# A change to a kernel

A Trainium2 kernel in Tile. Each change is traced through the code before it is run; then its result is given, and at the end why.

## The inputs

From the reference program:

~~~python
kernel_name = 'mk_pixart_seq_d2_seqx_r4_0e4c78'
~~~

The reference program's inputs, by name, type and shape:

~~~text
x: float32 [4, 512, 256]
cond_1024: float32 [4, 256]
ctx_1024: float32 [4, 64, 256]
mask_BxS2_bf0: bool [4, 64]
L0_xcond_ada_w: float32 [256, 1536]
L0_xcond_ada_b: float32 [1536]
L0_xcond_qkv_w: float32 [256, 768]
L0_xcond_qkv_b: float32 [768]
L0_xcond_sa_proj_w: float32 [256, 256]
L0_xcond_sa_proj_b: float32 [256]
L0_xcond_q_w: float32 [256, 256]
L0_xcond_q_b: float32 [256]
L0_xcond_kv_w: float32 [256, 512]
L0_xcond_kv_b: float32 [512]
L0_xcond_ca_proj_w: float32 [256, 256]
L0_xcond_ca_proj_b: float32 [256]
L0_xcond_fc1_w: float32 [256, 1024]
L0_xcond_fc1_b: float32 [1024]
L0_xcond_fc2_w: float32 [1024, 256]
L0_xcond_fc2_b: float32 [256]
L1_xcond_W_mod: float32 [256, 1536]
L1_xcond_b_mod: float32 [1536]
L1_xcond_W_qkv: float32 [256, 768]
L1_xcond_b_qkv: float32 [768]
L1_xcond_W_proj: float32 [256, 256]
L1_xcond_b_proj: float32 [256]
L1_xcond_W_qc: float32 [256, 256]
L1_xcond_b_qc: float32 [256]
L1_xcond_W_kvc: float32 [256, 512]
L1_xcond_b_kvc: float32 [512]
L1_xcond_W_cproj: float32 [256, 256]
L1_xcond_b_cproj: float32 [256]
L1_xcond_W_mlp1: float32 [256, 1024]
L1_xcond_b_mlp1: float32 [1024]
L1_xcond_W_mlp2: float32 [1024, 256]
L1_xcond_b_mlp2: float32 [256]
~~~

## The kernel

This version passes the check below. Lines that stand in the diff are not repeated here, as marked.

~~~python
from contextlib import ExitStack, nullcontext
import concourse.bass as bass
import concourse.tile as tile
from concourse import mybir
from concourse.masks import make_identity
from concourse._compat import with_exitstack
F32 = mybir.dt.float32
F32R = mybir.dt.float32r
I32 = mybir.dt.int32
AF = mybir.ActivationFunctionType
ALU = mybir.AluOpType
AX = mybir.AxisListType
PSUM = bass.MemoryType.PSUM
B, N, D, S, DF = 4, 512, 256, 64, 1024
NT = N // 128
EPS = 1e-6
SCALE = 0.25
BIG = 1e30
def rowb(ap, n=128):
    return ap.unsqueeze(0).broadcast_to([n, ap.shape[-1]])
def raw(ap):
    return ap.bitcast(F32)
class Stream:
    def __init__(self, gen, ahead=None):
        self.gen, self.used, self.done, self.ahead = gen, 0.0, False, ahead
    def step(self):
        try:
            with self.ahead() if self.ahead else nullcontext():
                self.used += next(self.gen) or 1.0
        except StopIteration:
            self.done = True
def side_by_side(*streams):
    live = [[s, s.used, q, r] for s, q, r in streams if not s.done]
    while live:
        e = min(live, key=lambda e: (e[0].used - e[1]) / (e[2] * e[3]))
        s, start, quota, _ = e
        if s.used - start >= quota - 1e-6:
            live.remove(e)
            continue
        s.step()
        if s.done:
            live.remove(e)
def run(gen):
    for _ in gen:
        pass
@with_exitstack
def tile_pixart2(ctx: ExitStack, tc: tile.TileContext, a: dict, out: bass.AP):
    nc = tc.nc
    pe, dve, act, pool, sp = nc.tensor, nc.vector, nc.scalar, nc.gpsimd, nc.sync
    const = ctx.enter_context(tc.tile_pool(name="const", bufs=1))
    wts = ctx.enter_context(tc.tile_pool(name="wts", bufs=1))
    work = ctx.enter_context(tc.tile_pool(name="work", bufs=2))
    psum = ctx.enter_context(tc.tile_pool(name="psum", bufs=2, space=PSUM))
    dram = ctx.enter_context(tc.tile_pool(name="dram", bufs=2, space=bass.MemoryType.DRAM))
    def bank(name, tag):
        return psum.tile([128, 512], F32, name=name, tag=tag, bufs=2 if tag in ("S", "ST") else 1)
# ... lines 57 to 64 stand in the diff
    condT = const.tile([128, 2, B], F32, name="condT")
    siluT = const.tile([128, 2, B], F32, name="siluT")
    one1 = const.tile([1, 128], F32R, name="one1")
    keep = const.tile([128, B], F32, name="keep")
    pair = const.tile([128, 32], F32, name="pair")
    pool.memset(pair, 0.0)
    for u in range(2):
        pool.memset(pair[64 * u:64 * u + 64, 16 * u:16 * u + 16], 1.0)
    mrow = const.tile([1, B * S], F32R, name="mrow")
    Qs = [const.tile([128, 2, 512], F32R, name=f"Qs{i}") for i in range(NQ)]
    Ks = [const.tile([128, 2, 512], F32R, name=f"Ks{i}") for i in range(NQ)]
    Kd = [dram.tile([128, 2, 2, B * S], F32, name=f"Kd{l}", bufs=1) for l in range(2)]
    Vd = [dram.tile([B, 128, 8, 32], F32, name=f"Vd{l}", bufs=1) for l in range(2)]
    L0 = dict(pre="L0_xcond_", mod="ada_w", modb="ada_b", qkv="qkv_w", qkvb="qkv_b", sp="sa_proj_w", spb="sa_proj_b",
              q="q_w", qb="q_b", kv="kv_w", kvb="kv_b", cp="ca_proj_w", cpb="ca_proj_b",
              f1="fc1_w", f1b="fc1_b", f2="fc2_w", f2b="fc2_b", lnctx=False, mask=True, gelu=AF.Gelu)
    L1 = dict(pre="L1_xcond_", mod="W_mod", modb="b_mod", qkv="W_qkv", qkvb="b_qkv", sp="W_proj", spb="b_proj",
              q="W_qc", qb="b_qc", kv="W_kvc", kvb="b_kvc", cp="W_cproj", cpb="b_cproj",
              f1="W_mlp1", f1b="b_mlp1", f2="W_mlp2", f2b="b_mlp2", lnctx=True, mask=False, gelu=AF.Gelu_apprx_tanh)
    LAY = (L0, L1)
    def inp(l, k):
        return a[LAY[l]["pre"] + LAY[l][k]]
    latest = []
    def split_into(wh, wl, src, ncol, nm, tag):
        nk = wh.shape[1]
        if ncol <= 256:
            pieces = [(slice(c, c + 2), slice(0, ncol)) for c in range(0, nk, 2)]
        else:
            pieces = [(slice(c, c + 1), slice(f, min(ncol, f + 512))) for f in range(0, ncol, 512) for c in range(nk)]
        for i, (cs, fs) in enumerate(pieces):
            shape = [cs.stop - cs.start, fs.stop - fs.start]
            stg = work.tile([128] + shape, F32, name=f"stg{nm}{i}", tag=tag, bufs=TB[tag])
            sp.dma_start(out=stg, in_=src[:, cs, fs])
            dve.tensor_copy(wh[:, cs, fs], stg)
            pool.tensor_tensor(wl[:, cs, fs], stg, raw(wh[:, cs, fs]), ALU.subtract)
            yield
    def load_split(l, key, nk, ncol, tag):
        wh = wts.tile([128, nk, ncol], F32R, name=f"{key}H{l}", tag=f"{key}H")
        wl = wts.tile([128, nk, ncol], F32R, name=f"{key}L{l}", tag=f"{key}L")
        W[l][key] = wh, wl
        yield from split_into(wh, wl, inp(l, key).rearrange("(c p) f -> p c f", p=128), ncol, f"{key}{l}", tag)
    def load_cols(l, key, n):
        t = wts.tile([128, n], F32, name=f"{key}c{l}", tag=f"{key}c")
        sp.dma_start(out=t, in_=inp(l, key).rearrange("(j p) -> p j", p=128))
        return t
    def load_row(l, key, lo, hi):
        t = wts.tile([128, hi - lo], F32, name=f"{key}r{l}", tag=f"{key}r")
        sp.dma_start(out=t, in_=rowb(inp(l, key)[lo:hi]))
        return t
    W = [dict(m={}), dict(m={})]
    def load_qkv(l, tag):
        W[l]["qkvbc"] = load_cols(l, "qkvb", 6)
# ... lines 117 to 123 stand in the diff
        yield from load_split(l, "q", 2, D, tag)
    def load_cp(l, tag):
        W[l]["cpbr"] = load_row(l, "cpb", 0, D)
        yield from load_split(l, "cp", 2, D, tag)
    def load_f1(l, tag):
# ... lines 129 to 135 stand in the diff
        for i, ((lh, ll), (rh, rl)) in enumerate(zip(lhs, rhs)):
            pe.matmul(out=out, lhsT=lh, rhs=rh, start=start and i == 0, stop=False)
            pe.matmul(out=out, lhsT=lh, rhs=rl, start=False, stop=False)
            pe.matmul(out=out, lhsT=ll, rhs=rh, start=False, stop=stop and i == n - 1)
    def tchunks(T, lo, hi):
        return [(T[:, 0, c, lo:hi], T[:, 1, c, lo:hi]) for c in range(2)]
    def wchunks(w, lo, hi):
        return [(w[0][:, c, lo:hi], w[1][:, c, lo:hi]) for c in range(w[0].shape[1])]
    def mod_cols(l, names):
        w = inp(l, "mod").rearrange("(c p) f -> p c f", p=128)
        m = W[l]["m"]
        if "mb" not in m:
            m["mb"] = load_cols(l, "modb", 12)
        mb = m["mb"]
        for name in names:
            i = dict(sh_a=0, s1_a=1, sh_m=3, s1_m=4)[name]
            wt = work.tile([128, 2, 256], F32, name=f"mw{l}{i}", tag="g1", bufs=TB["g1"])
            sp.dma_start(out=wt, in_=w[:, :, i * 256:(i + 1) * 256])
            t = wts.tile([128, 2, B], F32, name=f"{name}{l}", tag=f"{name}{l}")
            ps = bank(f"modp{l}{i}", "h1")
            for j in range(2):
                for c in range(2):
                    pe.matmul(out=ps[:, j * 4:j * 4 + 4], lhsT=wt[:, c, j * 128:(j + 1) * 128], rhs=siluT[:, c, :],
                              start=c == 0, stop=c == 1)
            for j in range(2):
                if name[1] == "1":
                    dve.tensor_scalar(t[:, j, :], ps[:, j * 4:j * 4 + 4], mb[:, 2 * i + j:2 * i + j + 1], 1.0, ALU.add, ALU.add)
                else:
                    dve.tensor_scalar(t[:, j, :], ps[:, j * 4:j * 4 + 4], mb[:, 2 * i + j:2 * i + j + 1], None, ALU.add)
            m[name] = t
# ... lines 166 to 172 stand in the diff
            for c in range(2):
# ... lines 174 to 182 stand in the diff
        st = work.tile([128, n, 6], F32, name=f"st{nm}", tag="st" + tg)
        mv = work.tile([128, n, 2], F32, name=f"mv{nm}", tag="mv" + tg)
        for t in range(n):
            dve.bn_stats(st[:, t, :], xt[:, t, :])
            dve.bn_aggr(mv[:, t, :], st[:, t, :])
        ve = work.tile([128, n], F32, name=f"ve{nm}", tag="ve" + tg)
        pool.tensor_scalar(ve, mv[:, :, 1], EPS, None, ALU.add)
        rs = work.tile([128, n], F32, name=f"rs{nm}", tag="rs" + tg)
        pool.tensor_tensor(rs, ve, mhalf[:, 0:n], ALU.pow)
        for t in range(n):
            dve.tensor_scalar(out[:, t, :], xt[:, t, :], mv[:, t, 0:1], rs[:, t:t + 1], ALU.subtract, ALU.mult)
    def turn2(ps, rows):
        for c in range(2):
            for t in range(2):
                pe.transpose(ps[:, c * 256 + t * 128:c * 256 + (t + 1) * 128], rows[:, t, c * 128:(c + 1) * 128], ident)
        return ps.rearrange("p (c n) -> p c n", c=2)
    def parts(H, L, y, lo=pool):
        dve.tensor_copy(H, y)
        lo.tensor_tensor(L, y, raw(H), ALU.subtract)
    def modulated(T, at, pt, b, sh, s1, nm, tag, lo=pool):
        y = work.tile([128, 2, 256], F32, name=f"y{nm}", tag=tag, bufs=TB[tag])
        for c in range(2):
            act.activation(y[:, c, :], pt[:, c, :], AF.Identity, bias=sh[:, c, b:b + 1], scale=s1[:, c, b:b + 1])
# ... lines 206 to 212 stand in the diff
            return bank(name, tags[nb[0] % len(tags)])
        l, b, nm = job.l, job.b, f"a{job.n}"
        m = W[l]["m"]
        w, bc = W[l]["qkv"], W[l]["qkvbc"]
        T = work.tile([128, 2, 2, 512], F32R, name=f"T{nm}", tag="T", bufs=1)
        for hf in range(2):
            xn = work.tile([128, 2, D], F32, name=f"xn{nm}{hf}", tag="xp", bufs=TB["xp"])
            ln_rows(xn, x[b][:, 2 * hf:2 * hf + 2, :], 2, f"{nm}{hf}", "p")
            yield 1
            pt = turn2(pbank(f"lnp{nm}{hf}"), xn)
            modulated(T, hf * 256, pt, b, m["sh_a"], m["s1_a"], f"{nm}{hf}", "xp", lo)
            yield 1
        job.qd = dram.tile([256, 3, 512], F32R, name=f"qd{job.n}", tag="qd", bufs=4)
        job.kd = dram.tile([256, 3, 512], F32R, name=f"kd{job.n}", tag="kd", bufs=4)
        Tc = tchunks(T, 0, 512)
        for j in range(2):
            for k, dst in ((0, job.qd), (2, job.kd)):
                un = f"{'qk'[k // 2]}{nm}{j}"
                ps = pbank(f"pr{un}")
                prods(ps, wchunks(w, (k + j) * 128, (k + j + 1) * 128), Tc)
                y = work.tile([128, 512], F32, name=f"y{un}", tag="xp", bufs=TB["xp"])
                act.activation(y, ps, AF.Identity, bias=bc[:, k + j:k + j + 1])
                cmp = work.tile([128, 2, 512], F32R, name=f"cmp{un}", tag="cmp", bufs=NC)
                parts(cmp[:, 0, :], cmp[:, 1, :], y, lo)
                put_rows(dst, cmp, j, k == 0)
                yield 6
        for t2 in range(2):
            ps = pbank(f"vp{nm}{t2}")
            for i in range(2):
                t = 2 * t2 + i
                prods(ps[:, i * 256:(i + 1) * 256], tchunks(T, t * 128, (t + 1) * 128), wchunks(w, 512, 768))
            for i in range(2):
                if 1 < job.n < B:
                    v = work.tile([128, 16, 17], F32, name=f"V{nm}{2 * t2 + i}", tag="xp", bufs=TB["xp"])
                else:
                    v = work.tile([128, 16, 17], F32, name=f"V{nm}{2 * t2 + i}", tag="V", bufs=8)
                pool.memset(v[:, :, 16:17], 1.0)
                r = lambda ap: ap.rearrange("p (h d) -> p h d", d=16)
                dve.tensor_tensor(v[:, :, 0:16], r(ps[:, i * 256:(i + 1) * 256]), r(W[l]["bv"]), ALU.add)
                if 1 < job.n < B:
                    vd = dram.tile([128, 16 * 17], F32, name=f"Vs{nm}{2 * t2 + i}", bufs=1)
                    sp.dma_start(out=vd, in_=v.rearrange("p h d -> p (h d)"))
                    v = vd
                job.V.append(v)
            yield 6
    def put_rows(dst, cmp, j, is_q):
        d = dst[128 * j:128 * j + 128]
        if is_q:
            sp.dma_start(out=raw(d[:, 0:2, :]), in_=raw(cmp))
            sp.dma_start(out=raw(d[:, 2, :]), in_=raw(cmp[:, 0, :]))
        else:
            sp.dma_start(out=raw(d[:, 0:2, :]), in_=raw(cmp[:, 0, :]).unsqueeze(1).broadcast_to([128, 2, 512]))
            sp.dma_start(out=raw(d[:, 2, :]), in_=raw(cmp[:, 1, :]))
    def stack(job, qd):
        n = (4 * job.n + qd) % NQ
        for dst, src in ((Qs[n], job.qd), (Ks[n], job.kd)):
            v = src.rearrange("(q i p r) g n -> q p (r g) i n", q=4, i=2, p=2)
            for par in range(2):
                ins = sp.dma_start(out=raw(dst[64 * par:64 * par + 48, :, :]), in_=raw(v[qd, par])).ins
        latest[:] = [ins]
        job.QK[qd] = (Qs[n], Ks[n])
    def self_pass1(job, qd):
        nm = f"s{job.n}_{qd}"
        Q, K = job.QK[qd]
        mx = work.tile([128, 16], F32, name=f"mx{nm}", tag="mx")
        for i in range(2):
            for qt in range(4):
                for par in range(2):
                    r = 64 * par
                    s = bank(f"S{nm}{i}{par}{qt}", "S")
                    pe.matmul(out=s, lhsT=Q[r:r + 62, i, qt * 128:(qt + 1) * 128], rhs=K[r:r + 62, i, :], start=True, stop=True)
                    k = par * 8 + i * 4 + qt
                    dve.tensor_reduce(mx[:, k:k + 1], s, AX.X, ALU.max, negate=True)
                    yield 1
        mhl = work.tile([128, 2, 2, 8], F32R, name=f"mhl{nm}", tag="mhl")
        mp = mx.rearrange("p (r k) -> p r k", r=2)
        dve.tensor_copy(mhl[:, :, 0, :], mp)
        dve.tensor_tensor(mhl[:, :, 1, :], mp, raw(mhl[:, :, 0, :]), ALU.subtract)
        pm = bank(f"pm{nm}", "S")
        pe.transpose(pm[0:32, 0:128], raw(mhl).rearrange("p r u k -> p (r u k)"), ident)
        mr = work.tile([32, 128], F32R, name=f"mr{nm}", tag="mr", bufs=1)
        act.copy(mr, pm[0:32, 0:128])
        for par in range(2):
            r = 64 * par + 62
            ins = sp.dma_start(out=raw(Q[r:r + 2, :, :]), in_=raw(mr[16 * par:16 * par + 16, :])).ins
        latest[:] = [ins]
        yield 1
    def self_pass2(job, qd):
        nm = f"t{job.n}_{qd}"
        Q, K = job.QK[qd]
        for kt in range(4):
            P = []
            for g in range(4):
                i, par = g // 2, g % 2
                r = 64 * par
                st = bank(f"ST{nm}{kt}{g}", "ST")
                pe.matmul(out=st, lhsT=K[r:r + 64, i, kt * 128:(kt + 1) * 128], rhs=Q[r:r + 64, i, :], start=True, stop=True)
                p = work.tile([128, 512], F32, name=f"P{nm}{kt}{g}", tag="P", bufs=NP)
                e = act.activation(p, st, AF.Exp, scale=SCALE).ins
                P.append(p)
                yield 1
            for g in range(4):
                mm = pe.matmul(out=pv[32 * g:32 * g + 17, :], lhsT=job.V[kt][:, 4 * qd + g, :], rhs=P[g], start=kt == 0, stop=kt == 3).ins
                if g == 0:
                    tc.add_manual_dep(mm, e.name, mybir.DependencyInfo(mybir.DependencyClass.Sync, mybir.DependencyReason.DATA),
                                      reason="side by side")
            yield 4
        oraw = work.tile([128, 512], F32, name=f"or{nm}", tag="oraw", bufs=1)
        act.copy(oraw, pv)
        pt = bank(f"op{nm}", "ST")
        for qt in range(4):
            pe.transpose(pt[:, qt * 128:(qt + 1) * 128], oraw[:, qt * 128:(qt + 1) * 128], ident)
        rl = work.tile([128, 4, 4, 1], F32, name=f"rl{nm}", tag="rl")
        lv = pt.rearrange("p (t g c) -> p t g c", t=4, g=4)
        dve.reciprocal(rl, lv[:, :, :, 16:17])
        ov = job.otok.rearrange("p t (q g d) -> p t q g d", q=4, g=4)
# ... lines 329 to 450 stand in the diff
                yield 2
            if i >= 1:
                turn(units[i - 1])
                yield 1
# ... lines 455 to 477 stand in the diff
            for i in range(2):
# ... lines 479 to 502 stand in the diff
        kt = work.tile([128, 2, 2, 512], F32R, name=f"kvT{l}", tag="G", bufs=1)
# ... lines 504 to 510 stand in the diff
        cv = a["ctx_1024"].rearrange("(i b) s d -> i b s d", b=2)
        for i in range(2):
            for bb in range(2):
# ... lines 514 to 520 stand in the diff
            pd = pt[:, c, :].rearrange("p (b s) -> p b s", b=B)
            for u in range(2):
                act.copy(Td[:, 0, c, :, u, :], pd)
                dve.tensor_tensor(Td[:, 1, c, :, u, :], pd, raw(Td[:, 0, c, :, u, :]), ALU.subtract)
        yield
        tk = [(Td[:, 0, c, :, 0, :], Td[:, 1, c, :, 0, :]) for c in range(2)]
        for j in range(2):
            ps = bank(f"kcp{nm}{j}", "h0")[:, 0:256]
            prods(ps, wchunks(kvw, j * 128, (j + 1) * 128), tk)
            y = work.tile([128, 2, 256], F32, name=f"kcy{nm}{j}", tag="g0", bufs=TB["g0"])
            act.activation(y[:, 0, :], ps, AF.Identity, bias=kvbc[:, j:j + 1])
            kc = work.tile([128, 2, 256], F32R, name=f"kcs{nm}{j}", tag="kc", bufs=1)
            parts(kc[:, 0, :], kc[:, 1, :], y[:, 0, :])
            sp.dma_start(out=Kd[l][:, j], in_=raw(kc))
            yield
        for b in range(B):
            ps = bank(f"vcp{nm}{b}", "h0")
            prods(ps[:, 0:256], [(T[:, 0, c, b * 128:(b + 1) * 128], T[:, 1, c, b * 128:(b + 1) * 128]) for c in range(2)],
                  wchunks(kvw, 256, 512))
            vt = work.tile([128, 8, 32], F32, name=f"vt{nm}{b}", tag="Vc", bufs=1)
            pool.memset(vt, 0.0)
            r = lambda ap: ap.rearrange("p (i u d) -> p i u d", u=2, d=16)
            for u in range(2):
                us = slice(64 * u, 64 * u + 64)
                dve.tensor_tensor(vt[us, :, 16 * u:16 * u + 16], r(ps[us, 0:256])[:, :, u, :], r(bvc[us])[:, :, u, :], ALU.add)
            sp.dma_start(out=Vd[l][b], in_=vt)
            yield
    sp.dma_start(out=x[0], in_=a["x"][0].rearrange("(t p) d -> p t d", p=128))
    for c in range(2):
        sp.dma_start(out=condT[:, c, :], in_=a["cond_1024"][:, c * 128:(c + 1) * 128].rearrange("b p -> p b"))
    act.activation(siluT, condT, AF.Silu)
# ... lines 552 to 558 stand in the diff
    for t, e in zip(Qs + Ks, [dve, dve, pool] * 2):
        e.memset(raw(t), 0.0)
    dve.memset(pv, 0.0)
# ... lines 562 to 568 stand in the diff
    mc = const.tile([128, B], I32, name="mc")
# ... lines 570 to 582 stand in the diff
            sp.dma_start(out=x[b], in_=a["x"][b].rearrange("(t p) d -> p t d", p=128))
            yield
        yield from mod_rows(0)
        yield from load_sp(0, "g1")
        yield from cross_prep(0)
        yield from load_q(0, "g1")
        yield from load_cp(0, "g1")
        yield from mod_cols(0, ("sh_m", "s1_m"))
        yield from load_f1(0, "g1")
        yield from load_f2(0, "g1")
# ... lines 593 to 609 stand in the diff
            beside.append((Stream(prepare(), None), QZ))
        if n == 0:
            early = (c for k in range(1, B) for c in pre(jobs[k], PTAGS))
            beside.append((Stream(early, lead(PP, n)), QE))
        elif n + 1 < B:
            for t in range(4):
                v = work.tile([128, 16, 17], F32, name=f"V{n + 1}_{t}", tag="V", bufs=8)
                sp.dma_start(out=v.rearrange("p h d -> p (h d)"), in_=jobs[n + 1].V[t])
                jobs[n + 1].V[t] = v
        elif n + 1 < NJ:
# ... lines 620 to 648 stand in the diff
def kernel(**inputs):
    import numpy as _np
    import concourse.bacc as _bacc
    import concourse.tile as _tile
    from concourse import mybir as _mybir
    from concourse.bass_utils import run_bass_kernel_spmd as _run
    nc = _bacc.Bacc("TRN2", target_bir_lowering=False, num_devices=1)
    arrays, args = {}, {}
    for name, v in inputs.items():
        v = _np.ascontiguousarray(v)
        if v.dtype.kind == "b":
            wide = _np.zeros(v.shape + (4,), _np.uint8)
            wide[..., 0] = v.view(_np.uint8)
            v = wide.view(_np.int32)[..., 0]
        arrays[f"in_{name}_dram"] = v
        args[name] = nc.dram_tensor(f"in_{name}_dram", v.shape, _mybir.dt.from_np(v.dtype), kind="ExternalInput").ap()
    outs = []
    for i, (shape, dtype) in enumerate(_OUTS):
        dt = _mybir.dt.from_np(_np.dtype(dtype))
        outs.append(nc.dram_tensor(f"out_{i}_dram", shape, dt, kind="ExternalOutput").ap())
    with _tile.TileContext(nc, schedule_with_timeline_sim=True) as tc:
        tile_pixart2(tc, args, outs[0])
    r = _run(nc, [arrays], core_ids=[0])
    return r.results[0]["out_0_dram"]
~~~

## The check

Each version is built for the chip and then run in the instruction-level simulator with its race detector on. The run must end, and the outputs must be finite and agree with the reference within bounds. A version can fail by a data race, a semaphore race, a deadlock, NaN or inf, wrong values, a read of memory that it has not written, or a refusal by the build. The simulator fills memory that was never written with NaN and refuses most reads of bytes that still belong to an earlier tile. Tile gives a tile its slot at its first write; tiles of one tag take their slots in the order in which the code first writes them, while other ready work may be reordered; a deadlock over slots is found when the kernel is built.

## Change 1, to the kernel above

~~~diff
--- before.py
+++ after.py
@@ -57,8 +57,7 @@
     pv = bank("pv", "pv")
     ident = const.tile([128, 128], F32, name="ident")
     make_identity(nc, ident)
-    blk = const.tile([128, 8], F32, name="blk")
-    dve.tensor_reduce(blk, ident.rearrange("p (h r) -> p h r", h=8), AX.X, ALU.add)
+    Kb = const.tile([128, 2, 2, 512], F32R, name="Kb")
     mhalf = const.tile([128, 4], F32, name="mhalf")
     pool.memset(mhalf, -0.5)
     x = [const.tile([128, NT, D], F32, name=f"x{b}") for b in range(B)]
@@ -117,7 +116,6 @@
         W[l]["bv"] = load_row(l, "qkvb", 512, 768)
         yield from load_split(l, "qkv", 2, 768, tag)
     def load_sp(l, tag):
-        W[l]["spbr"] = load_row(l, "spb", 0, D)
         yield from load_split(l, "sp", 2, D, tag)
     def load_q(l, tag):
         W[l]["qbc"] = load_cols(l, "qb", 2)
@@ -129,7 +127,6 @@
         W[l]["f1bc"] = load_cols(l, "f1b", 8)
         yield from load_split(l, "f1", 2, DF, tag)
     def load_f2(l, tag):
-        W[l]["f2br"] = load_row(l, "f2b", 0, D)
         yield from load_split(l, "f2", 8, D, tag)
     def prods(out, lhs, rhs, start=True, stop=True):
         n = len(lhs)
@@ -166,7 +163,7 @@
             yield
     def mod_rows(l):
         w = inp(l, "mod").rearrange("(c p) f -> p c f", p=128)
-        for name, i in (("g_a", 2), ("g_m", 5)):
+        for name, i, bias in (("g_a", 2, "spb"), ("g_m", 5, "f2b")):
             wt = work.tile([128, 2, 256], F32, name=f"mw{l}{i}", tag="g1", bufs=TB["g1"])
             sp.dma_start(out=wt, in_=w[:, :, i * 256:(i + 1) * 256])
             ps = bank(f"modp{l}{i}", "h1")
@@ -174,9 +171,11 @@
                 pe.matmul(out=ps[0:B, 0:256], lhsT=siluT[:, c, :], rhs=wt[:, c, :], start=c == 0, stop=c == 1)
             bt = work.tile([B, 2, 256], F32, name=f"mgb{l}{i}", tag="g1", bufs=TB["g1"])
             sp.dma_start(out=bt[:, 0, :], in_=rowb(inp(l, "modb")[i * 256:(i + 1) * 256], B))
-            dve.tensor_tensor(bt[:, 1, :], ps[0:B, 0:256], bt[:, 0, :], ALU.add)
-            gd = dram.tile([B, 256], F32, name=f"{name}d{l}", tag=f"{name}d{l}", bufs=1)
-            sp.dma_start(out=gd, in_=bt[:, 1, :])
+            sp.dma_start(out=bt[:, 1, :], in_=rowb(inp(l, bias), B))
+            dve.tensor_tensor(bt[:, 0, :], ps[0:B, 0:256], bt[:, 0, :], ALU.add)
+            dve.tensor_tensor(bt[:, 1, :], bt[:, 0, :], bt[:, 1, :], ALU.mult)
+            gd = dram.tile([B, 512], F32, name=f"{name}d{l}", tag=f"{name}d{l}", bufs=1)
+            sp.dma_start(out=gd, in_=bt.rearrange("b u d -> b (u d)"))
             W[l]["m"][name] = gd
             yield
     def ln_rows(out, xt, n, nm, tg):
@@ -206,7 +205,7 @@
         parts(T[:, 0, :, at:at + 256], T[:, 1, :, at:at + 256], y, lo)
     class Job:
         pass
-    def pre(job, tags=("mq",), lo=pool):
+    def pre(job, tags=("h0",), lo=pool):
         nb = [0]
         def pbank(name):
             nb[0] += 1
@@ -329,122 +328,134 @@
         dve.tensor_tensor(ov[:, :, qd], lv[:, :, :, 0:16], rl.broadcast_to([128, 4, 4, 16]), ALU.mult)
         yield 1
     def gate_row(l, name, b, nm):
-        g = work.tile([128, D], F32, name=f"{name}{nm}", tag=name, bufs=1)
-        sp.dma_start(out=g, in_=W[l]["m"][name][b:b + 1, :].broadcast_to([128, D]))
+        g = work.tile([128, 2, D], F32, name=f"{name}{nm}", tag=name, bufs=1)
+        sp.dma_start(out=g.rearrange("p u d -> p (u d)"), in_=W[l]["m"][name][b:b + 1, :].broadcast_to([128, 2 * D]))
         return g
     def cross_keys(job):
         l, b, nm = job.l, job.b, f"x{job.n}"
-        kc = work.tile([128, 2, 2, 1, S], F32, name=f"kc{nm}", tag="kc", bufs=1)
-        sp.dma_start(out=kc[:, :, :, 0, :], in_=Kd[l][:, :, :, b * S:(b + 1) * S])
+        for g in range(8):
+            rows = slice(16 * g, 16 * g + 16)
+            sp.dma_start(out=raw(Kb[rows, :, :, S * g:S * (g + 1)]), in_=Kd[l][rows, :, :, b * S:(b + 1) * S])
         job.Vc = work.tile([128, 8, 32], F32, name=f"Vc{nm}", tag="Vc", bufs=1)
         sp.dma_start(out=job.Vc, in_=Vd[l][b])
-        job.Kb = work.tile([128, 2, 2, 512], F32R, name=f"Kb{nm}", tag="Kb", bufs=1)
-        for j in range(2):
-            for h in range(2):
-                pool.tensor_tensor(job.Kb[:, j, h].rearrange("p (g k) -> p g k", g=8), kc[:, j, h].broadcast_to([128, 8, S]),
-                                   blk.unsqueeze(2).broadcast_to([128, 8, S]), ALU.mult)
-    def post(job, hf, tags):
-        l, b, nm = job.l, job.b, f"p{job.n}_{hf}_"
-        w, m = W[l], W[l]["m"]
-        sx = x[b][:, 2 * hf:2 * hf + 2, :]
-        g, nb = f"g{hf}", [0]
-        def hbank(name):
-            nb[0] += 1
-            return bank(name, tags[nb[0] % len(tags)])
-        def new_T(un):
-            return work.tile([128, 2, 2, 256], F32R, name=f"T{un}{nm}", tag=f"T{hf}", bufs=1)
-        def tmp(un, shape=(2, 256)):
-            return work.tile([128] + list(shape), F32, name=f"{un}{nm}", tag=g, bufs=TB[g])
-        def next_weights(load):
-            if l == 0 and b == B - 1:
+    class Half:
+        def __init__(self, job, hf, lane, nm):
+            self.tags, self.g, self.tT, self.bT, self.tO = lane
+            self.job, self.hf, self.nm, self.nb = job, hf, f"{nm}{job.n}_{hf}_", 0
+            self.sx = x[job.b][:, 2 * hf:2 * hf + 2, :]
+        def bank(self, name):
+            self.nb += 1
+            return bank(f"{name}{self.nm}", self.tags[self.nb % len(self.tags)])
+        def T(self, un):
+            return work.tile([128, 2, 2, 256], F32R, name=f"T{un}{self.nm}", tag=self.tT, bufs=self.bT)
+        def tmp(self, un, shape=(2, 256)):
+            return work.tile([128] + list(shape), F32, name=f"{un}{self.nm}", tag=self.g, bufs=TB[self.g])
+        def next_weights(self, load):
+            job = self.job
+            if job.l == 0 and job.b == B - 1:
                 job.used[load] = job.used.get(load, 0) + 1
                 if job.used[load] == 2:
-                    run(load(1, g))
-        def rows_T(rows, un):
-            T = new_T(un)
-            pt = turn2(hbank(f"tp{un}{nm}"), rows)
+                    run(load(1, self.g))
+        def rows_T(self, rows, un):
+            T = self.T(un)
+            pt = turn2(self.bank(f"tp{un}"), rows)
             act.copy(T[:, 0], pt)
             dve.tensor_tensor(T[:, 1], pt, raw(T[:, 0]), ALU.subtract)
             return T
-        def project(T, wk, un):
-            ps = hbank(f"{un}{nm}")
+        def project(self, T, wk, un):
+            ps = self.bank(un)
             for i in range(2):
                 prods(ps[:, i * 256:(i + 1) * 256], tchunks(T, i * 128, (i + 1) * 128), wchunks(wk, 0, D))
             return ps.rearrange("p (t d) -> p t d", t=2)
-        def add_gated(ps, bias, gate, un):
-            t = tmp(f"gt{un}")
-            dve.tensor_tensor(t, ps, bias.unsqueeze(1).broadcast_to([128, 2, D]), ALU.add)
-            pool.tensor_tensor(t, t, gate.unsqueeze(1).broadcast_to([128, 2, D]), ALU.mult)
-            pool.tensor_tensor(sx, sx, t, ALU.add)
+        def gate(self, name):
+            g = gate_row(self.job.l, name, self.job.b, self.nm)
+            pool.tensor_tensor(self.sx, self.sx, g[:, 1:2, :].broadcast_to([128, 2, D]), ALU.add)
+            return g[:, 0:1, :].broadcast_to([128, 2, D])
+        def add_gated(self, ps, gate, un):
+            t = self.tmp(f"gt{un}")
+            dve.tensor_tensor(t, ps, gate, ALU.mult)
+            for i in range(2):
+                fast(self.job).tensor_tensor(self.sx[:, i, :], self.sx[:, i, :], t[:, i, :], ALU.add)
+    def fast(job):
+        return dve if job.n == NJ - 1 else pool
+    def stage_a(job, hf, lane, laneq):
+        o, oq = Half(job, hf, lane, "p"), Half(job, hf, laneq, "p")
+        l, b, nm, w, sx = job.l, job.b, o.nm, W[job.l], o.sx
+        gate = o.gate("g_a")
+        T = o.rows_T(job.otok[:, 2 * hf:2 * hf + 2, :], "o")
+        yield 1
+        o.add_gated(o.project(T, w["sp"], "sp"), gate, "a")
+        yield 3
+        o.next_weights(load_sp)
         if hf == 0:
-            job.g_a = gate_row(l, "g_a", b, nm)
             cross_keys(job)
-        T = rows_T(job.otok[:, 2 * hf:2 * hf + 2, :], "o")
-        yield 1
-        add_gated(project(T, w["sp"], "sp"), w["spbr"], job.g_a, "a")
-        yield 3
-        next_weights(load_sp)
-        xn = tmp("xc")
-        ln_rows(xn, sx, 2, f"c{nm}", g)
-        yield 1
-        T = rows_T(xn, "c")
-        pool.tensor_tensor(sx, sx, w["cpbr"].unsqueeze(1).broadcast_to([128, 2, D]), ALU.add)
-        yield 1
-        ps = hbank(f"qc{nm}").rearrange("p (j n) -> p j n", j=2)
-        y = tmp("yq")
+        xn = o.tmp("xc")
+        ln_rows(xn, sx, 2, f"c{nm}", o.g)
+        yield 1
+        T = o.rows_T(xn, "c")
+        yield 1
+        ps = o.bank("qc").rearrange("p (j n) -> p j n", j=2)
+        y = o.tmp("yq")
         for j in range(2):
             prods(ps[:, j, :], wchunks(w["q"], j * 128, (j + 1) * 128), tchunks(T, 0, 256))
         for j in range(2):
             act.activation(y[:, j, :], ps[:, j, :], AF.Identity, bias=w["qbc"][:, j:j + 1])
-        Q = work.tile([128, 2, 2, 256], F32R, name=f"Q{nm}", tag=f"T{hf}", bufs=1)
-        parts(Q[:, 0], Q[:, 1], y)
+        job.Q[hf] = Q = oq.T("q")
+        parts(Q[:, 0], Q[:, 1], y, fast(job))
+        o.next_weights(load_q)
+        job.done["a", hf] = True
         yield 3
-        next_weights(load_q)
-        oT = work.tile([128, 2, 256], F32, name=f"oT{nm}", tag=f"oT{hf}", bufs=1)
+    def stage_b(job, hf, lane):
+        while ("a", hf) not in job.done:
+            lanes["a"].step()
+        o = Half(job, hf, lane, "p")
+        l, b, nm, w, sx, Q = job.l, job.b, o.nm, W[job.l], o.sx, job.Q[hf]
+        pool.tensor_tensor(sx, sx, w["cpbr"].unsqueeze(1).broadcast_to([128, 2, D]), ALU.add)
+        oT = work.tile([128, 2, 256], F32, name=f"oT{nm}", tag=o.tO, bufs=1)
         units = [(qt, j) for qt in range(2) for j in range(2)]
         E, Pt = {}, {}
         def scores(u):
             qt, j = u
             un = f"{nm}{qt}{j}"
-            s = hbank(f"cS{un}")
+            s = o.bank(f"cS{qt}{j}")
             qh, ql = (Q[:, h, j, qt * 128:(qt + 1) * 128] for h in range(2))
             masked = LAY[l]["mask"]
             sv = s.rearrange("p (h k) -> p h k", h=8)
-            pe.matmul(out=s, lhsT=qh, rhs=job.Kb[:, j, 0], start=True, stop=False)
-            pe.matmul(out=s, lhsT=qh, rhs=job.Kb[:, j, 1], start=False, stop=False)
-            pe.matmul(out=s, lhsT=ql, rhs=job.Kb[:, j, 0], start=False, stop=not masked)
+            pe.matmul(out=s, lhsT=qh, rhs=Kb[:, j, 0], start=True, stop=False)
+            pe.matmul(out=s, lhsT=qh, rhs=Kb[:, j, 1], start=False, stop=False)
+            pe.matmul(out=s, lhsT=ql, rhs=Kb[:, j, 0], start=False, stop=not masked)
             if masked:
                 pe.matmul(out=sv, lhsT=one1, rhs=mrow[:, b * S:(b + 1) * S].unsqueeze(1).broadcast_to([1, 8, S]),
                           start=False, stop=True)
-            mx = work.tile([128, 8], F32, name=f"mxx{un}", tag="mx" + g)
+            mx = work.tile([128, 8], F32, name=f"mxx{un}", tag="mx" + o.g)
             dve.tensor_reduce(mx, sv, AX.X, ALU.max)
-            e = tmp(f"E{un}", (8, S))
+            e = o.tmp(f"E{qt}{j}", (8, S))
             dve.tensor_tensor(e, sv, mx.unsqueeze(2).broadcast_to([128, 8, S]), ALU.subtract)
             act.activation(e, e, AF.Exp, scale=SCALE)
             E[u] = e
         def turn(u):
             un = f"{nm}{u[0]}{u[1]}"
             ef = E.pop(u).rearrange("p h k -> p (h k)")
-            pt = hbank(f"cT{un}")
+            pt = o.bank(f"cT{u[0]}{u[1]}")
             for i in range(4):
                 pe.transpose(pt[:, i * 128:(i + 1) * 128], ef[:, i * 128:(i + 1) * 128], ident)
-            p = tmp(f"cP{un}", (512,))
+            p = o.tmp(f"cP{u[0]}{u[1]}", (512,))
             if LAY[l]["mask"]:
                 act.mul(p, pt, keep[:, b:b + 1])
             else:
                 act.copy(p, pt)
             Pt[u] = p
         def values(qt):
-            o = hbank(f"cO{nm}{qt}").rearrange("p (v j n) -> p v j n", v=2, j=2)
+            ov = o.bank(f"cO{qt}").rearrange("p (v j n) -> p v j n", v=2, j=2)
             for j in range(2):
                 p = Pt.pop((qt, j))
                 for v in range(2):
                     for i in range(4):
-                        pe.matmul(out=o[32 * i:32 * i + 32, v, j, :], lhsT=pair if v else job.Vc[:, 4 * j + i, :],
+                        pe.matmul(out=ov[32 * i:32 * i + 32, v, j, :], lhsT=pair if v else job.Vc[:, 4 * j + i, :],
                                   rhs=p[:, i * 128:(i + 1) * 128], start=True, stop=True)
             rl = work.tile([128, 2, 128], F32, name=f"rlx{nm}{qt}", tag="rlx", bufs=1)
-            dve.reciprocal(rl, o[:, 1])
-            dve.tensor_tensor(oT[:, :, qt * 128:(qt + 1) * 128], o[:, 0], rl, ALU.mult)
+            dve.reciprocal(rl, ov[:, 1])
+            dve.tensor_tensor(oT[:, :, qt * 128:(qt + 1) * 128], ov[:, 0], rl, ALU.mult)
         for i in range(len(units) + 1):
             if i < len(units):
                 scores(units[i])
@@ -455,23 +466,28 @@
                 if i % 2 == 0:
                     values(units[i - 1][0])
                     yield 2
-        T = new_T("x")
-        parts(T[:, 0], T[:, 1], oT)
-        yield 1
-        dve.tensor_tensor(sx, project(T, w["cp"], "cp"), sx, ALU.add)
+        T = o.T("x")
+        parts(T[:, 0], T[:, 1], oT, fast(job))
+        yield 1
+        dve.tensor_tensor(sx, o.project(T, w["cp"], "cp"), sx, ALU.add)
+        o.next_weights(load_cp)
+        job.done["b", hf] = True
         yield 3
-        next_weights(load_cp)
-        if hf == 0:
-            job.g_m = gate_row(l, "g_m", b, nm)
-        xn = tmp("xm")
-        ln_rows(xn, sx, 2, f"m{nm}", g)
-        yield 1
-        T = new_T("m")
-        modulated(T, 0, turn2(hbank(f"tpm{nm}"), xn), b, m["sh_m"], m["s1_m"], f"m{nm}", g)
-        yield 1
-        G = work.tile([128, 8, 256], F32, name=f"G{nm}", tag="T" if hf else "G", bufs=1)
+    def stage_c(job, hf, lane):
+        while ("b", hf) not in job.done:
+            lanes["b"].step()
+        o = Half(job, hf, lane, "b")
+        l, b, nm, w, m = job.l, job.b, o.nm, W[job.l], W[job.l]["m"]
+        xn = o.tmp("xm")
+        ln_rows(xn, o.sx, 2, f"m{nm}", o.g)
+        gate = o.gate("g_m")
+        yield 1
+        T = o.T("m")
+        modulated(T, 0, turn2(o.bank("tpm"), xn), b, m["sh_m"], m["s1_m"], f"m{nm}", o.g, fast(job))
+        yield 1
+        G = work.tile([128, 8, 256], F32, name=f"G{nm}", tag=o.tO, bufs=1)
         for f2 in range(4):
-            ps = hbank(f"f1{nm}{f2}")
+            ps = o.bank(f"f1{f2}")
             for i in range(2):
                 f = 2 * f2 + i
                 prods(ps[:, i * 256:(i + 1) * 256], wchunks(w["f1"], f * 128, (f + 1) * 128), tchunks(T, 0, 256))
@@ -479,24 +495,24 @@
                 f = 2 * f2 + i
                 act.activation(G[:, f, :], ps[:, i * 256:(i + 1) * 256], AF.Identity, bias=w["f1bc"][:, f:f + 1])
             yield 3
-        next_weights(load_f1)
+        o.next_weights(load_f1)
         act.activation(G, G, LAY[l]["gelu"])
-        ps = hbank(f"f2{nm}")
+        ps = o.bank("f2")
         for f2 in range(4):
             fs = slice(2 * f2, 2 * f2 + 2)
-            H = work.tile([128, 2, 256], F32R, name=f"H{nm}{f2}", tag=f"H{hf}", bufs=HB)
-            L = work.tile([128, 2, 256], F32R, name=f"L{nm}{f2}", tag=f"L{hf}", bufs=HB)
-            parts(H, L, G[:, fs, :], dve if f2 in FD else pool)
+            H = work.tile([128, 2, 256], F32R, name=f"H{nm}{f2}", tag="H", bufs=HB)
+            L = work.tile([128, 2, 256], F32R, name=f"L{nm}{f2}", tag="L", bufs=HB)
+            parts(H, L, G[:, fs, :], dve if f2 in FD else fast(job))
             for i in range(2):
                 prods(ps[:, i * 256:(i + 1) * 256],
                       [(H[:, u, i * 128:(i + 1) * 128], L[:, u, i * 128:(i + 1) * 128]) for u in range(2)],
                       [(w["f2"][0][:, 2 * f2 + u, :], w["f2"][1][:, 2 * f2 + u, :]) for u in range(2)],
                       start=f2 == 0 and i == 0, stop=f2 == 3 and i == 1)
             yield 3
-        add_gated(ps.rearrange("p (t d) -> p t d", t=2), w["f2br"], job.g_m, "m")
+        o.add_gated(ps.rearrange("p (t d) -> p t d", t=2), gate, "m")
         if l == 1:
-            sp.dma_start(out=out[b].rearrange("(t p) d -> p t d", p=128)[:, 2 * hf:2 * hf + 2, :], in_=sx)
-        next_weights(load_f2)
+            sp.dma_start(out=out[b].rearrange("(t p) d -> p t d", p=128)[:, 2 * hf:2 * hf + 2, :], in_=o.sx)
+        o.next_weights(load_f2)
         yield 1
     def cross_prep(l):
         nm = f"k{l}"
@@ -504,7 +520,7 @@
         kvw = (kt[:, 0], kt[:, 1])
         yield from split_into(kt[:, 0], kt[:, 1], inp(l, "kv").rearrange("(c p) f -> p c f", p=128), 512, f"kv{l}", "g0")
         kvbc = load_cols(l, "kvb", 4)
-        bvc = work.tile([128, D], F32, name=f"bvc{l}", tag="oT0", bufs=1)
+        bvc = work.tile([128, D], F32, name=f"bvc{l}", tag="oT", bufs=1)
         sp.dma_start(out=bvc, in_=rowb(inp(l, "kvb")[256:512]))
         yield
         ct = work.tile([128, 2, D], F32, name=f"ctx{l}", tag="g0", bufs=TB["g0"])
@@ -514,7 +530,7 @@
                 sp.dma_start(out=ct[64 * bb:64 * bb + 64, i, :], in_=cv[i, bb])
         if LAY[l]["lnctx"]:
             ln_rows(ct, ct, 2, nm, "g0")
-        T = work.tile([128, 2, 2, 512], F32R, name=f"T{nm}", tag="Kb", bufs=1)
+        T = Kb
         Td = T.rearrange("p h c (b u s) -> p h c b u s", b=B, u=2)
         pt = turn2(bank(f"ctp{nm}", "h0"), ct)
         for c in range(2):
@@ -552,7 +568,7 @@
     run(mod_cols(0, ("sh_a", "s1_a")))
     run(load_qkv(0, "g0"))
     sp.dma_start(out=x[1], in_=a["x"][1].rearrange("(t p) d -> p t d", p=128))
-    ones = work.tile([2, 8, 128], F32R, name="ones", tag="otok", bufs=1)
+    ones = work.tile([2, 8, 128], F32R, name="ones", tag="otok", bufs=2)
     pool.memset(raw(ones), 1.0)
     pool.memset(raw(one1), 1.0)
     o2 = raw(ones).rearrange("p a b -> p (a b)").rearrange("p (i n) -> p i n", i=2)
@@ -562,7 +578,7 @@
     for t in Ks:
         for par in range(2):
             sp.dma_start(out=raw(t[64 * par + 62:64 * par + 64, :, :]), in_=o2)
-    mu = work.tile([1, B * S], I32, name="mu", tag="oT1", bufs=1)
+    mu = work.tile([1, B * S], I32, name="mu", tag="oT", bufs=1)
     msk = a["mask_BxS2_bf0"]
     sp.dma_start(out=mu, in_=msk.rearrange("b s -> (b s)").unsqueeze(0))
     pool.tensor_scalar(mrow, mu, -BIG, None, ALU.mult)
@@ -570,13 +586,12 @@
     for u in range(2):
         sp.dma_start(out=mc[64 * u:64 * u + 64, :], in_=msk.rearrange("b s -> s b"))
     pool.tensor_scalar(keep, mc, -1.0, 1.0, ALU.mult, ALU.add)
-    jobs = []
+    jobs, NJ = [], 2 * B
     for n in range(2 * B):
         j = Job()
         j.n, j.l, j.b = n, n // B, n % B
-        j.V, j.QK, j.used = [], {}, {}
+        j.V, j.QK, j.used, j.Q, j.done = [], {}, {}, {}, {}
         jobs.append(j)
-    NJ = len(jobs)
     NS = 4 * NJ
     def prepare():
         for b in range(2, B):
@@ -593,17 +608,26 @@
         yield from mod_cols(1, ("sh_a", "s1_a", "sh_m", "s1_m"))
         yield from mod_rows(1)
         yield from cross_prep(1)
+        pool.memset(raw(Kb), 0.0)
     def lead(p, n):
         o = p[n] if isinstance(p, (list, tuple)) else p
         return (lambda: tc.high_priority(offset=o)) if o else None
     def quad(s):
         return jobs[s // 4], s % 4
-    run(pre(jobs[0], ["mq", "S", "ST"], dve))
+    run(pre(jobs[0], ["h0", "S", "ST"], dve))
     stack(jobs[0], 0)
     stack(jobs[0], 1)
     first = Stream((c for s in range(NS) for c in self_pass1(*quad(s))), lead(P1, 0))
     while first.used < 17 + AHEAD:
         first.step()
+    halves = [(j, k) for j in jobs for k in range(2)][:-1]
+    lanes = dict(a=Stream(c for j, k in halves for c in stage_a(j, k, LA, LB)),
+                 b=Stream(c for j, k in halves for c in stage_b(j, k, LB)),
+                 c=Stream(c for j, k in halves for c in stage_c(j, k, LC)))
+    def due(n, f):
+        h = 2 * (n - 1)
+        db, dc = (DB, DC) if n < NJ - 1 else (DB + (DB7 - DB) * f, DC + (DC7 - DC) * f)
+        return dict(a=9 * (h + min(2, 2 * f * SA)), b=20 * (h + 2 * f - db), c=27 * (h + 2 * f - dc))
     for n in range(NJ + 1):
         beside = []
         if n == 0:
@@ -620,29 +644,35 @@
             if n + 1 == B:
                 run(load_qkv(1, "xp"))
             beside.append((Stream(pre(jobs[n + 1]), lead(PP, n)), QP))
-        if n >= 1:
-            end = n == NJ
-            beside.append((Stream(post(jobs[n - 1], 0, TAIL[0] if end else ["h0"]), lead(PH, n)), QH))
-            beside.append((Stream(post(jobs[n - 1], 1, TAIL[1] if end else ["h1"]), lead(PH, n)), QH))
         if n == NJ:
-            side_by_side(*[(st, 1e9, 1.0) for st, _ in beside])
+            last = jobs[-1]
+            t = Stream(c for g in (stage_a(last, 1, LA2, LB2), stage_b(last, 1, LB2), stage_c(last, 1, LC2)) for c in g)
+            LA[0][:], LB[0][:], LC[0][:] = TA, TB_, TC
+            side_by_side((t, 1e9, 1.0), *[(st, 1e9, r) for st, r in zip(lanes.values(), RT)])
             break
         job = jobs[n]
-        job.otok = work.tile([128, NT, D], F32, name=f"ot{n}", tag="otok", bufs=1)
+        job.otok = work.tile([128, NT, D], F32, name=f"ot{n}", tag="otok", bufs=2)
         for u in range(4):
             s = 4 * n + u
             steps = [(Stream(self_pass2(job, u), lead(P2, n)), 33.0, 1.0)]
             if s + 2 < NS:
                 stack(*quad(s + 2))
             steps.append((first, 17.0, 1.0))
+            if n >= 1:
+                to = due(n, (u + 1) / 4)
+                steps += [(st, to[k] - st.used, 1.0) for k, st in lanes.items() if to[k] > st.used]
             side_by_side(*steps, *[(st, q / 4 if u < 3 else 1e9, q / 4e9 if u == 3 else 1.0) for st, q in beside])
-TB = dict(g0=3, g1=3, xp=3)
-TAIL = (["h0", "mq", "S"], ["h1", "ST"])
-NQ, NP, HB, NC = 3, 4, 2, 1
+TB = dict(g0=2, gb=3, g1=2, xp=3)
+LA, LB, LC = (["h0"], "g0", "Ta", 1, None), (["h2"], "gb", "Q", 2, "oT"), (["h1"], "g1", "Tc", 1, "G")
+LA2, LB2, LC2 = (["h0", "ST"], "xp", "cmp", 1, None), (["h0", "ST"], "xp", "Q", 2, "kc"), (["h0", "ST"], "xp", "cmp", 1, "T")
+TA, TB_, TC = ["h0", "S"], ["h2", "S"], ["h1", "S"]
+RT = (1.0, 1.0, 1.0)
+SA, DB, DC, DB7, DC7 = 1.0, 0.6, 1.4, 0.3, 0.8
+NQ, NP, HB, NC = 3, 4, 1, 1
 FD = (1, 3)
 P1, P2, PP, PH = 0, 0, 0, 0
-QP, QH, QE, QZ = 80.0, 50.0, 200.0, 80.0
-PTAGS = ("mq",)
+QP, QE, QZ = 80.0, 200.0, 80.0
+PTAGS = ("h0",)
 AHEAD = 0
 _INS = None
 _OUTS = [((4, 512, 256), "float32")]
~~~

### Trace

1. The hunks in order.
- const: `blk` goes, `Kb` [128,2,2,512] F32R becomes one constant tile.
- `load_sp`, `load_f2`: the rows `spbr`, `f2br` go.
- `mod_rows`: `bt[:,0]` holds the gate, `bt[:,1]` gate times bias, `gd` is [B,512].
- `pre`: default bank tag "mq" becomes "h0".
- `gate_row`: [128,2,D]. `cross_keys`: eight DMAs into diagonal blocks of `Kb`.
- `post` splits into `stage_a`, `stage_b`, `stage_c` on lanes LA, LB, LC, with tags Ta, Q, Tc, gb, oT, G, H, L.
- `cross_prep`: `bvc` on "oT", `T = Kb`. `ones` and `otok` get bufs=2, `mu` goes on "oT".
- `prepare` ends with `pool.memset(raw(Kb), 0.0)`.
- Driver: `lanes`, `due`, tail lanes LA2, LB2, LC2, bank lists TA, TB_, TC, new TB, HB=1.

2. PSUM banks. Before: pv 1, S 2, ST 2, mq, h0, h1, 8 in all. After: pv 1, S 2, ST 2, h0, h1, h2, again 8 of 8.

3. SBUF, bytes per partition, only what changes. Kb moves from work to const, 8192 either way. Temporary slots are about 2048 B, and g0+g1+xp = 9 slots becomes 2+3+2+3 = 10: +2048. T0+T1 (8192) becomes Ta + 2 Q + Tc (16384): +8192. otok is 4·256·4 = 4096, one more: +4096. g_a, g_m: +2048. H/L from 4 tags × 2 × 2048 to 2 × 1 × 2048: −12288. oT0+oT1 to oT: −2048. spbr, f2br: −2048. blk −32. "kc" stays 2048 (`kc` [128,2,256] before, `oT` [128,2,256] now). "cmp" and "T" keep 4096 and 8192. The statistics tags "gb" and "xp" add a few hundred bytes. Net growth is near zero.

4. Arithmetic of the gates. The old update was sx + (ps + bias)·gate. The new one adds `g[:, 1:2, :]` = gate·bias in `gate()` and later `t = ps·gate`; the sum is equal. Does the early add spoil a layer norm? In `stage_a` the add comes before `add_gated`, and `ln_rows` follows both. In `stage_c`, `ln_rows(xn, o.sx, ...)` is written before `gate = o.gate("g_m")`, so Tile orders the write after the reads. The `cpbr` add in `stage_b` is traced after `job.done["a", hf]`, which follows the "c" norm. `bt` and `ps[0:B]` both start at partition 0, and `dve.tensor_tensor(t, ps, gate, ...)` has one PSUM input. Nothing is amiss here.

5. Are the off-diagonal blocks of `Kb` zero? `cross_prep(0)` and `cross_prep(1)` write all of it through `Td`, then the memset clears it. `prepare` runs at n = 0, and at u = 3 its quota is `1e9`, so it ends there at the latest. Lanes first step under `if n >= 1`. Each `cross_keys` rewrites rows 16g..16g+16, columns 64g..64g+64, for g = 0..7, the blocks that `blk` used to select. The zeros survive.

6. Does `cross_keys(job k+1)` overwrite `Kb` before `stage_b(job k, 1)` reads it? Trace order decides what is read. A quota test precedes each step, so a step runs while used < target. `stage_a` costs 1+3+1+1+3 = 9, and `cross_keys` sits in step 3, which runs when used reaches base+4. `stage_b` costs 8 (scores) + 4 (turn) + 4 (values) + 1 + 3 = 20.
- n = 1: a targets 4.5, 9, 13.5, 18; b targets 20(0.5−0.6) < 0, then 8, 18, 28; c targets 27(2f−1.4): negative twice, 2.7, 16.2.
- After u = 3, b has run job 0, half 1 as: scores0 (22), scores1 (24), turn0 (25), scores2 (27), turn1 (28). scores3, values(0) and values(1) remain.
- n = 2, u = 0: a starts at 18 with quota 4.5, b at 28 with quota 10. a runs rows_T (19), project (22), and since 4 < 4.5 also step 3, when its ratio 4/4.5 = 0.89 is the least.
- b's steps: values0 (30, ratio 0.2), scores3 (32, 0.4), turn2 (33), turn3 (34, 0.6), values1 (36, 0.8), parts (37, 0.9). All start at ratios up to 0.8, below 0.89. So scores3 and values1 precede `cross_keys`.
- The same order covers "Vc" (bufs=1): the new `job.Vc` is first written after `values(1)`.

7. Last trips. n = 7, h = 12: db at f = 0.25 is 0.525, so b goes from 20(12−0.6) = 228 to 239.5, quota 11.5. values1 starts at 6/11.5 and is still ahead of a at 0.89. Job 6, half 0 gets its keys then. In the tail `cross_keys(job 7)` comes from lane a, at half index 14. After n = 7, u = 3: a = 126, b target 20(14−0.3) = 274 = base 260 + 14. Steps end at 2, 4, 5, 7, 8, 10, 12, 13, 14, so values1 (14→16) of job 6, half 1 is left. The tail picks by least cost spent, ties in the order t, a, b, c: t step (1), a step 1 (1), b values1 (2), and only later a step 3. The old `Vc` is read first.

8. The tail stream t needs `job.Vc` and `Kb` of job 7. Its `stage_b` begins at cost 9; lane a ran `cross_keys` at cost 4. t's `stage_a` uses "xp" (3 slots): gta, xc, yq, each dead before the next. In its `stage_b` the live set peaks at E, next E and P, then P0, P1, E2: three slots. Lane b on "gb" has the same pattern with 3.

9. "Q" slots (bufs=2), holding both `oq.T("q")` and `o.T("x")`. Steady state: at n = 1, u = 2, b stops at 19 (parts done, Tx0 written, Q0 dead since scores3); a stops at 14. At u = 3 a runs step 4, b projects Tx0, and a writes Q1. Next, Tx1 takes a slot while Q1 is dead. At most two are live. Tail: Tx of job 6 half 1 is written at b cost 2 and read at cost 3. Lane a writes Q(7,0) at cost 6, t writes Q(7,1) at cost 6. Each dies at its scores3, about 12 cost units into its own `stage_b`, before that stream's Tx at 16. No cycle.

10. Banks h0 and S shared across streams. `pre`, `cross_prep` and `stage_a` write and drain "h0" within one step. Long holders: the score bank dies in `scores`, `pt` in `turn`. The "f2" bank lives over four steps. For lane c in the tail, nb counts tpm 1, f1 2–5, f2 6, so `tags[6 % 2]` = "h1", used by no other tail stream. For t, f2 gets "h0". Lane a's last use of h0 comes near cost 9, long before t's cost of about 43. The lists mutate in place; job 6 half 0 in lane c stands at 27(14−0.8) = 356.4, so past its start at 324+27 = 351 into half 1, before its f2 bank. Its later banks are single-step or h1.

11. Other single slots. "g_a": the next `gate` follows the previous `add_gated`. "g_m": lane c half (6,1) frees it at about cost 18; (7,0) takes it after, and t's `stage_c` at cost 29 asks while (7,0) may hold it. Lane c reaches (7,0) at about cost 19 and keeps `gate` until about cost 45. t's `gate("g_m")` is traced at cost 29, inside that span. t's DMA waits for the release at (7,0)'s `add_gated`.

12. Does that wait close a cycle? t's gate add to its own sx waits, and its `add_gated` needs it. (7,0) must finish f2, needing H and L (bufs=1), whose first writes come before t's in trace order. t's H and L depend on G, T and xn, not on the gate; the sx add is a write after `ln_rows`. Each H dies in its step. The engine order comes from the scheduler, which may run other ready work. t's "h0" f2 bank is held, but lane c uses h1 and S. The chain resolves.

13. `next_weights`: `load(1, g)` fires on the second half of job 3, after its last read in that lane; job 4 uses the new `w[...]` later in the same lane. g0 and g1 with 2 slots hold one live temporary at that point or none. In `mod_rows`, `wt` and `bt` fill both g1 slots and die in the step.

14. No certain fault was found. The riskiest new access is the `cross_keys` rewrite of `Kb` and `Vc` against lane b, closed by the ratio order under `due` (0.8 below 0.89) and by the tail order in step 7. The next risk is a slot cycle on "g_m" in the tail. The version is expected to pass.

Verdict before the run: it passes the check (chance of passing: 66 in 100).

### Result

The version deadlocked.

~~~text
DeadlockException: Deadlock detected!
Tile g_ap7_0__11602 (needed by I-11603, InstDMACopy from kernel.py::332) is waiting for a slot of tag 'g_a' of pool 'work' (bufs=1); all of that tag's slots are held by g_ap7_1__11591.
Tile g_mb7_0__12046 (needed by I-12047, InstDMACopy from kernel.py::332) is waiting for a slot of tag 'g_m' of pool 'work' (bufs=1); all of that tag's slots are held by g_mb6_1__11516.
If the tiles on a line above must be live at the same time, raise bufs= for their tag or give some of them another tag.
  line 699, in kernel: with _tile.TileContext(nc, schedule_with_timeline_sim=True) as tc:
~~~

## Trying a fix

`g_ap7_0` waits for the only `g_a` slot, held by `g_ap7_1`. In window n = 7, lane c passes 351 and, through `("b", 1)`, forces lane b to 280. The tail then steps t (gate 7_1), a (gate 7_0), and b, whose `stage_b` of (7,0) forces lane a through `project` before t's second step. Both project banks are second picks, so "h0". (7,0) takes "h0" first and its `add_gated` needs `g_ap7_0`; `g_ap7_1` is freed only by t's `add_gated`, behind that bank. `g_mb6_1` is a consequence: lane c's last "f1" bank is queued on "S" behind blocked work. The fault is the new tail's stream order. Gates and banks need one order. Listing t last gives it without another `g_a` slot.

~~~diff
--- before.py
+++ after.py
@@ -649,5 +649,5 @@
             t = Stream(c for g in (stage_a(last, 1, LA2, LB2), stage_b(last, 1, LB2), stage_c(last, 1, LC2)) for c in g)
             LA[0][:], LB[0][:], LC[0][:] = TA, TB_, TC
-            side_by_side((t, 1e9, 1.0), *[(st, 1e9, r) for st, r in zip(lanes.values(), RT)])
+            side_by_side(*[(st, 1e9, r) for st, r in zip(lanes.values(), RT)], (t, 1e9, 1.0))
             break
         job = jobs[n]
~~~

Lane a opens (7,0), then lane b's first step traces the rest of that `stage_a`, all before t's gate. Both "g_a" and "h0" then go to (7,0) first, at no cost in space. `g_mb7_1` still asks while `g_mb7_0` is live, but its wait blocks only t's own updates, which lane c does not need. "Q" holds at most two live tiles. The remaining risk is a fault that this deadlock hid, such as numerics. Chance of passing: 77 in 100.

The patched version passed the check.

The run confirms that listing t last breaks the cycle, and that the "g_m" line needed no cure of its own; nothing was run on a chip. The patch cures the fault for the check, at the price of t's first place in the tail. `g_a` keeps its single slot, so t's gate copy waits for job 7 half 0. A second slot under `gate_row` was not tried.

## Why change 1 failed

What decides the case is a rule of the check: tiles of one tag are first written in the order in which the code writes them. Two streams that share two single-slot tags must therefore take both in one order, if each tag's holder is freed only by work that needs the other tag.

Before the change, `job.g_a` was fetched once per job, under `if hf == 0:`, and served both halves. The two tail streams also drew from separate bank lists, `(["h0", "mq", "S"], ["h1", "ST"])`. The change gave each half its own gate tile and put "h0" on both t's and lane a's lists.

The message does not name "h0"; the code gives it. The build stops here.

On a chip. The build stops while the instructions are being ordered, so no program exists and nothing reaches a chip.

The trace in hindsight. Step 7 put lane b at 274, "so values1 (14→16) of job 6, half 1 is left", assuming each lane stops at its own target. Step 10 took lane c's target, 356.4, for its position (its steps end at 356 and 359) and saw it "past its start", but did not apply the loop opening `stage_c`. Nor did any step apply the loop opening `stage_b` to the tail. There lane b's first step runs lane a through `cross_keys`, so the tail order in step 7, with `values1` in the tail and "only later a step 3", is false. Its conclusion that the old `Vc` is read first holds, because that `values1` was traced before the tail.

Step 11 closed "g_a" with "the next `gate` follows the previous `add_gated`", true inside one lane only; t and lane a both gate in their first tail steps. Step 10 tested "h0" only against t's f2 bank, not the two `project` banks. The tail costs in steps 8 and 9 (`cross_keys` at 4, Q(7,0) at 6) hold only as lane a's own count. Read against t's cost they are false: both happen while t stands at 1. Step 9's "written at b cost 2 and read at cost 3" is false too, because lane b had written and read that Tx before the tail.

Step 9 also has lane b stop at 19 at n = 1, u = 2. Its steps end at 17 and 20, and 17 is below the target of 18, so it projects Tx0 in that round and stops at 20. The loop opening `stage_c` would force the same, since lane c's target there is 2.7.

The "g_m" risk of steps 11 and 12 concerned another pair than the message names; the patched version still shares that tag and passes.

To carry over. When generators can step one another inside a loop, recompute every stream's position after the forced steps before fixing the trace order. Then, for two streams that share two single-slot tags, where each slot is freed only by work that needs the other tag, check that both tags are first written in the same stream order.
